# A change to a kernel

A Trainium2 kernel in raw Bass. Each change is traced through the code before it is run; then its result is given, and at the end why.

## The inputs

The reference program's inputs, by name, type and shape:

~~~text
L0_attn_x: float32 [1, 2048, 256]
L0_attn_q_w: float32 [256, 256]
L0_attn_q_b: float32 [256]
L0_attn_k_w: float32 [256, 256]
L0_attn_k_b: float32 [256]
L0_attn_v_w: float32 [256, 256]
L0_attn_v_b: float32 [256]
L0_attn_o_w: float32 [256, 256]
L0_attn_o_b: float32 [256]
L0_ffn_gate_w: float32 [704, 256]
L0_ffn_up_w: float32 [704, 256]
L0_ffn_down_w: float32 [256, 704]
L0_ffn_gate_s: float32 [704]
L0_ffn_up_s: float32 [704]
L0_ffn_down_s: float32 [256]
L0_c: float32 [1, 256]
L0_wmod: float32 [256, 1536]
L1_attn_wq: float32 [256, 256]
L1_attn_bq: float32 [256]
L1_attn_wk: float32 [256, 256]
L1_attn_bk: float32 [256]
L1_attn_wv: float32 [256, 256]
L1_attn_bv: float32 [256]
L1_attn_wo: float32 [256, 256]
L1_attn_bo: float32 [256]
L1_ffn_gate_w: float32 [8, 256]
L1_ffn_shared_wg: float32 [352, 256]
L1_ffn_shared_wu: float32 [352, 256]
L1_ffn_shared_wd: float32 [256, 352]
L1_ffn_exp_wg: float32 [8, 176, 256]
L1_ffn_exp_wu: float32 [8, 176, 256]
L1_ffn_exp_wd: float32 [8, 256, 176]
L1_c: float32 [1, 256]
L1_wmod: float32 [256, 1536]
~~~

## The kernel

This version passes the check below. Parts that the changes do not touch are left out, as marked.

~~~python
import math
from contextlib import ExitStack
import numpy as np
import concourse.bass as bass
from concourse import mybir
F32 = mybir.dt.float32
F16 = mybir.dt.float16
BF16 = mybir.dt.bfloat16
I32 = mybir.dt.int32
U32 = mybir.dt.uint32
ALU = mybir.AluOpType
ACT = mybir.ActivationFunctionType
# ... lines 13 to 18 left out
CH = 512
NCH = T // CH
TPC = CH // P
H = 16
HD = D // H
HG = 4
NG = H // HG
HP = HG // 2
NU = NCH * NG
# ... lines 28 to 48 left out
CAUSAL = (True, False)
LINES = (0, 1, 3, 4)
PRODUCTS = ((0, 0), (0, 1), (1, 0))
ROUTE = ((0, 3 * NT // 4), (3 * NT // 4, NT))
TILES = tuple((2 * (hi - lo) * P + NE * (P - 1)) // P for lo, hi in ROUTE)
# ... lines 54 to 64 left out
def steps_of(y, n):
    return TPC * (n // NG + 1) if CAUSAL[y] else NT
def first_step(y, n):
    return sum(steps_of(y, m) for m in range(n))
S0 = [0, first_step(0, NU), first_step(0, NU) + first_step(1, NU)]
# ... lines 70 to 75 left out
def block_work(y, block):
    n, r, q = block[2], block[4], block[5]
    return 100 + 2 * ((r + 1) * P if CAUSAL[y] and q == n // NG else CH)
def step_work(y, n, k):
    return HG * (60 + CH - (max(0, k - TPC * (n // NG)) * P if CAUSAL[y] else 0))
def spread_blocks(y, queue):
    work = [step_work(y, n, k) * (CHUNK_END.get(k, 1) if y and n and n % NG == 0 else 1) for n in range(NU) for k in range(steps_of(y, n))]
    queue = list(queue)
    given, ready, found = [[] for _ in work], {}, {}
    due = {n: sum(block_work(y, b) for b in queue if b[2] <= n) for n in range(NU)}
    done, target = 0, 0.0
    for s in range(placed_at(y, NU - 1)):
        rates = [(due[n] - target) * work[s] / sum(work[s:placed_at(y, n)]) for n in range(NU) if placed_at(y, n) > s]
# ... lines 89 to 103 left out
def during_attention(y, n, k):
    if not y:
        if k == 1 and NG <= n < 2 * NG:
            return [("load", 0, n - NG)] + [("wp", 0)] * (n == NG)
        s = first_step(0, n) + k - first_step(0, NG)
        more = [("wf", 0, k - 1)] if n == 2 * NG + 1 and 1 <= k < 1 + 2 * KD else []
        more += [("wp", k - 1)] if n == NG and k in (2, 3) else []
        more += [("wd", 0, k - 2)] if n == NG + 2 and 2 <= k < 2 + NC[0] else []
        return more + ([("zero", s // 2)] if s >= 0 and s % 2 == 0 and s // 2 < NTILE else [])
    if (n, k) in ((0, 1), (3, 0)):
        return [("load", 2 + int(n > 0))]
    if n == 1 and k % 2 == 0 and k < 4 * KD:
        return [("wf", 1, k // 2)]
    if n in (5, 6) and NS * (n - 5) + k < NX + NC[1] and k < NS:
        return [("wd", 1, NS * (n - 5) + k)]
    if n == NU - NG and k == 10:
        return [("lg", 0)]
    if n == NU - 2 and k >= 16 - RT_PIECES:
        return [("rt", 0, k - 16 + RT_PIECES)]
    if n == NU - 1 and k == 0:
        return [("px", 0), ("dp", 0, 0)]
    if n == NU - 1 and k < DP_PIECES:
        return [("dp", 0, k)]
    if n == NU - 1:
        return [("sx", 0, k - DP_PIECES)]
    return []
CHUNK_END = {2: 0.5, 3: 0.0, 4: 0.5, 5: 0.5, 6: 0.25}
TOKEN_STEPS = (7, 11, 12, 13)
NX = 2 * NE
NS = 12
RT_PIECES = 6
DP_PIECES = 4
def attention_walk(y, done):
    todo = [[b for b in pairs_of(y, n) if b not in done] for n in range(NU)]
    total = first_step(y, NU)
    first = 6 if todo[0] else 0
    out = todo[0] + [("mp", y, 0)] + todo[1][:2] + [("mt", y, 0), ("place", y, 0)] + todo[1][2:6] if todo[0] else []
    given, ready = spread_blocks(y, todo[1][first:] + [b for part in todo[2:] for b in part])
    for n in range(NU):
        steps = steps_of(y, n)
        for k in range(steps):
            s = first_step(y, n) + k
            work = given[s]
            first, second = ((len(work) + 1) // 2, len(work)) if len(work) < 3 else ((len(work) + 2) // 3, (2 * len(work) + 2) // 3)
            m, j = (n, k - 1) if k else (n - 1, steps_of(y, n - 1) - 1 if n else 0)
            out.append(("sc", y, s, n, k, 0))
            out += work[:first]
            if s:
                out.append(("pv", y, s - 1, m, j, 0))
            if n and n % NG == 0 and k in (3, 4, 5):
                out.append({3: ("oq", y, n // NG - 1), 4: ("sa", 2 * y + 1, n // NG - 1), 5: ("na", 2 * y + 1, n // NG - 1)}[k])
            out.append(("sc", y, s, n, k, 1))
            out += work[first:second]
# ... lines 157 to 163 stand in the diff
                out.append(("ft", y, n - 1))
            if n and n % NG == 0:
                i = n // NG - 1
                if k == 2:
                    out.append(("bt", y, i))
                if k == 3:
                    out.append(("op", y, i))
                if k == 4:
                    out.append(("st", 2 * y + 1, i))
                if k == 5:
                    out.append(("nm", 2 * y + 1, i))
                if k == 6:
                    out.append(("ln", 2 * y + 1, i))
                if k == 7:
                    out.append(("lh", 2 * y + 1, i))
                if k in TOKEN_STEPS and y:
                    out.append(("tk", i, TOKEN_STEPS.index(k)))
            for m in ready.get(s, []):
# ... lines 182 to 188 stand in the diff
    return [[("ft", y, NU - 1)], [("bt", y, i)], [("oq", y, i), ("op", y, i)],
            [("st", 2 * y + 1, i)], [("nm", 2 * y + 1, i)], [("ln", 2 * y + 1, i)]][k]
def early_blocks():
    first = [b for n in range(HG) for b in pairs_of(1, n) if b[5] == 0]
    return first + [b for n in range(HG) for q in range(1, NCH - 1) for b in pairs_of(1, n) if b[5] == q]
def hidden_pair(y, tc, c):
    return [("hg", y, tc, c), ("hid", y, tc, c)]
def down_halves(y, tc):
    return [("dn", y, tc, 0), ("dn", y, tc, 1)]
def ffn0_walk():
    out = []
    early = early_blocks()
    done = []
    loaded = [0]
    def blocks(count):
        for _ in range(count):
            ready = [b for b in early if b[5] < loaded[0]]
            if not ready:
                return
            early.remove(ready[0])
            out.append(ready[0])
            done.append(ready[0])
    for c in range(NC[0]):
        out.extend(hidden_pair(0, 0, c) + (tail(0, c) if c < 5 else []))
    def project_keys(p, count):
        out.append(("qk", 1, p, 1))
        blocks(count)
        out.extend([("ql", 1, p, 1), ("keys", 1, p)])
    def project_rows(p, count):
        out.append(("qk", 1, p, 0))
        blocks(count)
        out.append(("ql", 1, p, 0))
        if p == 0:
            out.append(("rows", 1, 0))
    for tc in range(1, NCH):
        p = tc - 1
        for c in range(NC[0]):
            out.append(("hg", 0, tc, c))
            blocks(1)
            out.append(("hid", 0, tc, c))
            blocks(1)
            if c == 0:
                out += [("dn", 0, p, 0), ("sa", 2, p)]
                if tc > 2:
                    loaded[0] = p
                blocks(2)
                out.append(("dn", 0, p, 1))
                loaded[0] = p
                blocks(2)
# ... lines 238 to 353 left out
IN_SLOT = ("mc", "md", "mg", "mr", "ln", "qk", "v", "max", "mt", "ft", "bt", "oq", "hg", "dm", "dn", "lg", "px", "tx", "gu", "th", "dw")
SUM_BANK = 3
SLOT_BANK = (4, 6, 0, 2, 0, 1, 2, 3, 4, 5)
TILE_SLOTS = {0: (8, 9), 2: (4, 5), 3: (6, 7)}
def slot_family(stage, item):
    if item[0] in ("tx", "gu", "th", "dw"):
# ... lines 360 to 364 left out
    if stage == 2:
        return (0, 1) if item[0] in ("max", "ft", "bt", "oq") or item[0:2] == ("ln", 1) else (2, 3)
# ... lines 367 to 369 left out
def adaln_two_layers(nc, a):
    ctx = ExitStack()
    with ctx:
        def sb(name, shape, dt=F32):
            return ctx.enter_context(nc.sbuf_tensor(name, shape, dt))
        def sem(name):
            return ctx.enter_context(nc.semaphore(name))
# ... lines 377 to 380 left out
        row_region = sb("row_region", [P, 2 * NG * HP * CH // 2])
        probs = sb("probs", [P, 2, HG, CH])
        hT = sb("hT", [P, NCH, KD * CH])
        attn_region = sb("attn_region", [P, 2 * KD * CH])
# ... lines 385 to 393 left out
        out_sb = sb("out_sb", [P, CH])
        rden = sb("rden", [P, TPC, HG])
        mrow_t = sb("mrow_t", [P, CH], F16)
# ... lines 397 to 411 left out
        half = sb("half", [P, TPC])
# ... lines 413 to 429 left out
        rows = row_region[:, 0:NG * HP * CH // 2].bitcast(F16).rearrange("p (g h t) -> p g h t", g=NG, h=HP)
# ... lines 431 to 435 left out
        stage0 = KW + 2 * NC[0] * CH
        SW = KD * CH
        stage = [key_region[:, stage0 + b * SW:stage0 + (b + 1) * SW].bitcast(F16).rearrange("p (f k t) -> p f k t", f=KD, k=2)
                 for b in range(2)]
        hid = [[key_region[:, o + b * n * CH:o + (b + 1) * n * CH].bitcast(F16).rearrange("p (c k t) -> p c k t", c=n, k=2)
# ... lines 441 to 452 left out
        w16_first = [row_region[:, NG * HP * CH // 2 + i * KD * D:NG * HP * CH // 2 + (i + 1) * KD * D].bitcast(F16).rearrange(
            "p (h k n) -> p h k n", h=2, k=KD) for i in range(3)]
        prob_words = probs[:, :, :, :].rearrange("p b h t -> p (b h t)")
# ... lines 456 to 458 left out
        sil = [probs[:, 0, b, :] for b in range(2)]
        utmp = [probs[:, 0, 2 + b, :] for b in range(2)]
        ND = (NC[0], NX + NC[1])
        raw_down = [row_region[:, NG * HP * CH // 2:NG * HP * CH // 2 + NC[0] * D].rearrange("p (c d) -> p c d", c=NC[0]),
# ... lines 463 to 497 left out
        ko = [2 * NC[1] * CH]
# ... lines 499 to 501 left out
        xT = [keys_after(2 * D // 2).bitcast(F16).rearrange("p (h k t) -> p h k t", h=2, k=KD) for b in range(2)]
        gate_x = [keys_after(FE) for b in range(2)]
        hid_x = [keys_after(FE) for b in range(2)]
        half_x = [keys_after(D).bitcast(F16).rearrange("p (c h t) -> p c h t", c=2, h=2) for b in range(2)]
        y_sb = [keys_after(D) for b in range(YB)]
        back = [keys_after(D) for b in range(GB)]
        psum = ctx.enter_context(nc.psum_tensor("psum", [P, 8, CH], F32))
        parts = nc.dram_tensor("parts", (2, 2, D, T), F16, kind="Internal").ap()
        sorted_x = [nc.dram_tensor(f"sorted_x{b}", (TILES[b] * P, 2 * D), F16, kind="Internal").ap() for b in range(2)]
        sorted_y = [nc.dram_tensor(f"sorted_y{b}", (TILES[b] * P, D), F32, kind="Internal").ap() for b in range(2)]
        s_x = [sem(f"x_loaded{tc}") for tc in range(NCH)]
        s_c = sem("c_loaded")
        s_ident = sem("identity_loaded")
        s_const = sem("constants_loaded")
        s_kc = sem("key_constants_loaded")
        s_wmod = [sem(f"modulation_weights_loaded{y}") for y in range(NLAY)]
        s_wattn = sem("attention_weights_loaded")
        s_wraw = sem("second_projection_weights_loaded")
        s_wh = sem("first_projection_weights_high")
        s_wl = sem("first_projection_weights_split")
        s_w16 = sem("second_projection_weights_split")
        s_wffn = [sem(f"ffn_weights_loaded{y}") for y in range(NLAY)]
        s_f16 = sem("ffn_weights_split")
        s_wdown = [sem(f"down_weights_loaded{y}") for y in range(NLAY)]
        s_high = sem("features_high_ready")
        s_low = sem("features_split")
        s_hi = sem("hidden_high_ready")
        s_lo = sem("hidden_low_ready")
        s_dve = sem("vector_chain")
        s_pool = sem("gpsimd_chain")
        s_ce = sem("exp_c_done")
        s_cs = sem("silu_c_spread")
        s_modc = sem("shifts_and_scales_ready")
        s_mod = sem("gates_ready")
        s_wo = sem("output_weights_scaled")
        s_wd = sem("down_weights_scaled")
        s_xb = sem("output_bias_added")
        s_mv = sem("ln_stats_ready")
        s_rstd = sem("ln_rstd_ready")
        s_xh = sem("normed_ready")
        s_fill = [sem(f"slot_filled{b}") for b in range(len(SLOT_BANK))]
        s_free = [sem(f"slot_drained{b}") for b in range(len(SLOT_BANK))]
        s_h = sem("high_part_ready")
        s_part = [sem(f"parts_stored{b}") for b in range(2)]
        s_key = [sem(f"keys_loaded{q}") for q in range(NCH)]
        s_rows = sem("first_chunk_rows_loaded")
        s_row = [sem(f"rows_loaded{g}") for g in range(NG)]
        s_mx = sem("maxima_ready")
        s_mp = sem("max_parts_ready")
        s_mrow = sem("max_rows_placed")
# ... lines 552 to 558 stand in the diff
        s_dp = sem("slots_and_experts_known")
        s_tok = sem("token_rows_ready")
        s_zero = sem("slots_cleared")
        s_sx = [sem(f"rows_scattered{b}") for b in range(2)]
        s_xs = [sem(f"tile_loaded{b}") for b in range(XB)]
        s_gx = sem("tile_gate_ready")
        s_hx = sem("tile_hidden_high_ready")
        s_yx = [sem(f"tile_stored{b}") for b in range(YB)]
        s_back = [sem(f"rows_gathered{b}") for b in range(GB)]
        s_cb = sem("routed_added")
        s_out = sem("output_stored")
        plan = stages()
        walk = [item for stage in plan for item in stage]
        slot, nth, seen = {}, {}, {}
        turn, count = {}, [0] * len(SLOT_BANK)
        first_of, last_before = {}, {}
        for n, items in enumerate(plan):
            used = set()
            for item in items:
                own = ({"hg": "hid", "oq": "op", "dm": "dn"}.get(item[0], item[0]), *item[1:])
                if item[0] in IN_SLOT and own not in slot:
                    family = slot_family(n, item)
                    turn[family] = turn.get(family, -1) + 1
                    b = family[turn[family] % len(family)]
                    count[b] += 1
                    slot[own] = (b, count[b])
                    if b not in used:
                        first_of[own] = n
                    used.add(b)
                elif item[0] == "op":
                    family = slot_family(n, ("oq", *item[1:]))
                    turn[family] = family.index(slot[own][0])
            last_before[n + 1] = tuple(count)
        for item in walk:
            seen[item[0]] = seen.get(item[0], 0) + 1
            nth[item] = seen[item[0]]
        def filled(*item):
            return s_fill[slot[item][0]], slot[item][1]
        def drained(*item):
            return s_free[slot[item][0]], slot[item][1]
        def bank_of(item):
            return SLOT_BANK[slot[item][0]]
        def bank(b):
            return psum[:, b, :]
        def both(b):
            return psum[:, b:b + 2, :].rearrange("p a n -> p (a n)")
        def rows_loaded(y, n):
            i, g = n // NG, n % NG
            if i == 0:
                return s_rows, 128 * (y + 1)
            return s_row[g], 128 * i if y == 0 else 128 * (NCH - 1) + 96 * i
        def parts_stored(y, tc, side):
            k = nth["qk", y, tc, side]
# ... lines 612 to 614 left out
        def split_of(q, tc):
            return s_low, nth["lh", q, tc]
# ... lines 617 to 622 left out
        def _(sp):
# ... lines 624 to 664 left out
            def store_parts(y, tc, side):
                k = nth["qk", y, tc, side]
                sp.wait_ge(*drained("qk", y, tc, side))
                for f in range(KD):
                    sp.dma_start(parts[side, :, f * P:(f + 1) * P, tc * CH:(tc + 1) * CH].rearrange("k f t -> f k t"),
                                 stage[(k - 1) % 2][:, f, :, :]).then_inc(s_part[(k - 1) % 2], 16)
            def first_row_constants(y):
                for par in range(2):
                    sp.dma_start(rows[64 * par:64 * par + C0, :, :, :].rearrange("p g h t -> p (g h) t"),
                                 a[f"row_const{y}"][:, :, 0:CH]).then_inc(s_rows, 16)
            def load_first_rows(y):
# ... lines 676 to 678 left out
                for par in range(2):
                    for k, part in enumerate(ROW_PARTS):
                        src = parts[0, part, :, 0:CH].rearrange("(h r c) t -> r c h t", r=2, c=HD)[par]
                        lo = 64 * par + C0 + HD * k
                        sp.dma_start(rows[lo:lo + HD, :, :, :].rearrange("p g h t -> p (g h) t"), src).then_inc(s_rows, 16)
            def load_rows(y, n):
                i, g = n // NG, n % NG
                sp.wait_ge(*parts_stored(y, i, 0))
                sp.wait_ge(s_e, HG * (S0[y] + first_step(y, n - NG + 1)))
                for par in range(2):
                    if y == 0:
                        sp.dma_start(rows[64 * par:64 * par + C0, g, :, :],
                                     a[f"row_const{y}"][:, 0:HP, i * CH:(i + 1) * CH]).then_inc(s_row[g], 16)
                    for k, part in enumerate(ROW_PARTS):
                        src = parts[0, part, g * GF:(g + 1) * GF, i * CH:(i + 1) * CH].rearrange(
                            "(h r c) t -> r c h t", r=2, c=HD)[par]
                        lo = 64 * par + C0 + HD * k
                        sp.dma_start(rows[lo:lo + HD, g, :, :], src).then_inc(s_row[g], 16)
            def load_keys(y, q):
                sp.wait_ge(*parts_stored(y, q, 1))
                if y and q == 0:
                    sp.wait_ge(s_e, HG * S0[1])
                tok = slice(q * CH, (q + 1) * CH)
                for par in range(2):
                    for k, part in enumerate(COL_PARTS):
                        src = parts[1, part, :, tok].rearrange("(h r c) t -> r c h t", r=2, c=HD)[par]
                        lo = 64 * par + C0 + HD * k
                        sp.dma_start(keys[lo:lo + HD, :, tok], src).then_inc(s_key[q], 16)
            def place_maximum(y, n):
                sp.wait_ge(*drained("mt", y, n))
                for h in range(HG):
                    lo = 64 * (h % 2) + M0
                    sp.dma_start(rows[lo:lo + 2, n % NG, h // 2, :], mrow_t[32 * h:32 * h + 2, :]).then_inc(s_mrow, 16)
            def load_x(tc):
                sp.dma_start(x_sb[:, tc * TPC:(tc + 1) * TPC, :],
                             a["x"][tc * CH:(tc + 1) * CH, :].rearrange("(t p) d -> p t d", p=P)).then_inc(s_x[tc], 16)
# ... lines 715 to 737 left out
            for it in walk:
# ... lines 739 to 774 left out
                elif it[0] == "ca" and it[2] and it[1] < 2 * TPC:
                    sp.wait_ge(s_cb, nth[it])
# ... lines 777 to 784 left out
        def _(pool):
# ... lines 786 to 790 left out
            def reciprocal_root(q, tc):
                j = nth["st", q, tc] - 1
# ... lines 793 to 798 left out
                nc.gpsimd.tensor_tensor(rstd[:, j % 2, :], vare[:, :], half[:, :], ALU.pow).then_inc(s_rstd, 1)
# ... lines 800 to 806 left out
            def add_bias(y, tc):
                pool.wait_ge(s_xh, nth["nm", 2 * y, tc])
# ... lines 809 to 859 left out
            def token_rows(tc, r):
                j = nth["nm", 3, tc] - 1
# ... lines 862 to 875 left out
            def max_halves(item):
                u = item[1] * NU + item[2]
                pool.wait_ge(s_mx, u + 1)
                if u:
                    pool.wait_ge(*filled("mt", (u - 1) // NU, (u - 1) % NU))
# ... lines 881 to 883 left out
            def scatter_rows(b, m):
                lo, hi = ROUTE[b]
                t, c = lo + m // 2, m % 2
                pool.wait_ge(s_zero, 16 * NTILE)
                pool.wait_ge(s_tok, hi // TPC)
# ... lines 889 to 891 left out
            def gather_rows(item):
                t, c = item[1:]
                k, b = nth[item] - 1, int(item[1] >= ROUTE[1][0])
# ... lines 895 to 901 left out
            def low_features(item):
                q, tc = item[1:]
                pool.wait_ge(s_high, nth[item])
# ... lines 905 to 907 left out
            def low_hidden(item):
                y, tc, c = item[1:]
                k, f = nth[item], fsize(y, c)
                pool.wait_ge(s_hi, k)
                nc.gpsimd.tensor_tensor(hid[y][tc % 2][0:f, c, 1, :], utmp[k % 2][0:f, :], hid[y][tc % 2][0:f, c, 0, :],
                                        ALU.subtract).then_inc(s_lo, 1)
            link(nc.gpsimd.memset(half[:, :], -0.5))
            pace = None
            for it in walk:
                if it[0] == "sc":
                    pace = s_p, HG * (S0[it[1]] + it[2])
                elif it[0] == "hg":
                    pace = s_g, nth[it]
                elif it[0] in ("hid", "gu", "dw"):
                    pace = filled(*it)
                if it[0] == "st":
                    reciprocal_root(*it[1:])
                elif it[0] == "ws":
                    low_weights()
                elif it[0] == "wo":
                    scale_wo(it[1])
                elif it[0] == "xb":
                    add_bias(*it[1:])
                elif it[0] == "wp":
                    split_projection(it[1])
                elif it[0] == "wf":
                    split_ffn(*it[1:])
                elif it[0] == "wd":
                    split_down(*it[1:])
                elif it[0] == "mp":
                    max_halves(it)
                elif it[0] == "lh":
                    low_features(it)
                elif it[0] == "hh" and it[1] == 0:
                    low_hidden(it)
                elif it[0] == "tk":
                    token_rows(*it[1:])
                elif it[0] == "sx":
                    pool.wait_ge(*pace)
                    scatter_rows(*it[1:])
                elif it[0] == "cb":
                    pool.wait_ge(*pace)
                    gather_rows(it)
        @block.tensor
        def _(pe):
            def open_slot(item):
                b, k = slot[item]
                if k >= 2:
                    pe.wait_ge(s_free[b], k - 1)
# ... lines 957 to 963 stand in the diff
                    if b == m and first_of.get(item) == 6:
                        for k in tiles:
                            pe.wait_ge(s_free[k], count[k])
                return bank_of(item)
            def modulation_gates(item):
                y = item[1]
                b = open_slot(item)
                for i, col in enumerate((2, 5)):
                    for k in range(KD):
                        mm = pe.matmul(bank(b)[:, i * D:(i + 1) * D], csb[:, y * KD + k, :],
                                       wmod[y][:, k, col * D:(col + 1) * D], start=(k == 0), stop=(k == KD - 1))
                mm.then_inc(filled(*item)[0], 1)
            def modulation_lines(item):
                y = item[1]
                b = open_slot(item)
                pe.wait_ge(s_cs, 1)
                pe.wait_ge(s_wmod[y], 16)
                for k in range(KD):
                    for j, part in enumerate(LINES):
                        mm = pe.matmul(bank(b)[32 * j:32 * j + 32, 0:D], csb[:, y * KD + k, 0:32],
                                       wmod[y][:, k, part * D:(part + 1) * D], start=(k == 0), stop=(k == KD - 1))
                mm.then_inc(filled(*item)[0], 1)
            def modulation_columns(item):
                y = item[1]
                b = open_slot(item)
                pe.wait_ge(*drained("mc", y))
                for c in range(KD):
                    mm = pe.transpose(bank(b)[:, c * P:(c + 1) * P], mod_lines[:, c * P:(c + 1) * P], ident[:, :])
                mm.then_inc(filled(*item)[0], 1)
            def modulation_rows(item):
                b = open_slot(item)
                for i, col in enumerate((4, 3)):
                    for k in range(KD):
                        mm = pe.matmul(bank(b)[:, i * D:(i + 1) * D], csb[:, KD + k, :], wmod[1][:, k, col * D:(col + 1) * D],
                                       start=(k == 0), stop=(k == KD - 1))
                mm.then_inc(filled(*item)[0], 1)
            def ln(item):
                q, tc = item[1:]
                b = open_slot(item)
                pe.wait_ge(s_xh, nth["nm", q, tc])
                for c in range(KD):
                    for t in range(TPC):
                        mm = pe.transpose(bank(b + c)[:, t * P:(t + 1) * P], xh[:, xh_buf(q, tc), t, c * P:(c + 1) * P], ident[:, :])
                mm.then_inc(filled(*item)[0], 1)
            def halves_of(y):
                if y:
                    pe.wait_ge(s_wattn, 208)
                    pe.wait_ge(s_w16, 1)
                else:
                    pe.wait_ge(s_wl, 1)
                return w16 if y else w16_first
            def project(item):
# ... lines 1016 to 1025 left out
                else:
                    wh = halves_of(y)[side]
                    pe.wait_ge(s_high, nth["lh", 2 * y, tc])
# ... lines 1029 to 1058 left out
            def max_pair(item):
                y, n, hp, r, q = item[1:]
                i, g = n // NG, n % NG
                b = open_slot(item)
                pe.wait_ge(*rows_loaded(y, n))
                pe.wait_ge(s_key[q], 96 * (y + 1))
                pe.wait_ge(s_kc, 64)
                last = CAUSAL[y] and q == i
                w = (r + 1) * P if last else CH
                for par in range(2):
                    at = slice(64 * par, 64 * par + KM)
                    mm = pe.matmul(bank(b + par)[:, 0:w], rows[at, g, hp, r * P:(r + 1) * P],
                                   keys[at, g * HP + hp, q * CH:q * CH + w], start=True, stop=not last)
                if last:
                    for z in range(2):
                        for par in range(2):
                            at = slice(64 * par, 64 * par + 64)
                            mm = pe.matmul(bank(b + par)[:, w - P:w], eye2[at, z, :], neg_m[at, z, :], start=False, stop=(z == 1))
                mm.then_inc(filled(*item)[0], 1)
            def max_transpose(item):
                b = open_slot(item)
                pe.wait_ge(s_mp, nth["mp", item[1], item[2]])
                for r in range(TPC):
                    mm = pe.matmul(bank(b)[:, r * P:(r + 1) * P], mp[:, r * HG:(r + 1) * HG, :].rearrange("p h c -> p (h c)"),
                                   identh[:, :], start=True, stop=True)
                mm.then_inc(filled(*item)[0], 1)
            def scores(y, s, n, jt, hp):
                i, g = n // NG, n % NG
                if jt == 0 and hp == 0:
                    pe.wait_ge(s_mrow, 64 * (y * NU + n + 1))
                if s == 0 and hp == 0:
                    for b in (2, 3):
                        pe.wait_ge(s_free[b], last_before[2 * y + 1][b])
                off = max(0, jt - TPC * i) * P if CAUSAL[y] else 0
                diag = CAUSAL[y] and jt >= TPC * i
                e = HG * (S0[y] + s) + 2 * hp
                for par in range(2):
                    if e + par >= 3:
                        pe.wait_ge(s_p, e + par - 2)
                    at = slice(64 * par, 64 * par + KS)
                    mm = pe.matmul(bank((e + par) % 3)[:, off:CH], keys[at, g * HP + hp, jt * P:(jt + 1) * P],
                                   rows[at, g, hp, off:CH], start=True, stop=not diag)
                    if not diag:
                        mm.then_inc(s_e, 1)
                if diag:
                    for z in range(2):
                        for par in range(2):
                            at = slice(64 * par, 64 * par + 64)
                            mm = pe.matmul(bank((e + par) % 3)[:, off:off + P], eye2[at, z, :], neg_e[at, z, :],
                                           start=False, stop=(z == 1))
                            if z == 1:
                                mm.then_inc(s_e, 1)
# ... lines 1111 to 1133 stand in the diff
            def back_transpose(item):
                y, i = item[1:]
                b = open_slot(item)
                pe.wait_ge(*drained("ft", y, NG * i + NG - 1))
                for f in range(KD):
                    for t in range(TPC):
                        mm = pe.transpose(bank(b + f)[:, t * P:(t + 1) * P], attn_n[:, t, f * P:(f + 1) * P], ident[:, :])
                mm.then_inc(filled(*item)[0], 1)
            def output(item, z):
                y, i = item[1:]
                if z == 0:
                    open_slot(item)
                    pe.wait_ge(*drained("bt", y, i))
                    pe.wait_ge(s_wo, y + 1)
                for t in range(2 * z, 2 * z + 2):
                    for f in range(KD):
                        mm = pe.matmul(both(bank_of(item))[:, t * D:(t + 1) * D], attn_t[:, f, t * P:(t + 1) * P], w_o[:, f, :],
                                       start=(f == 0), stop=(f == KD - 1))
                if z:
                    mm.then_inc(filled(*item)[0], 1)
            def gate(item):
                y, tc, c = item[1:]
                b = open_slot(("hid", y, tc, c))
                f = fsize(y, c)
                pe.wait_ge(s_f16, y + 1)
                pe.wait_ge(*split_of(2 * y + 1, tc))
                for m, (u, v) in enumerate(PRODUCTS):
                    for d in range(KD):
                        mm = pe.matmul(psum[0:f, b, :], up_gate[y][0][:, u, d, FB[y] + c * P:FB[y] + c * P + f], hT16[tc][:, v, d, :],
                                       start=(m + d == 0), stop=(m + d == len(PRODUCTS) + KD - 2))
                mm.then_inc(s_g, 1)
            def up(item):
                y, tc, c = item[1:]
                f, b = fsize(y, c), bank_of(item)
                for m, (u, v) in enumerate(PRODUCTS):
                    for d in range(KD):
                        mm = pe.matmul(psum[0:f, b + 1, :], up_gate[y][1][:, u, d, FB[y] + c * P:FB[y] + c * P + f], hT16[tc][:, v, d, :],
                                       start=(m + d == 0), stop=(m + d == len(PRODUCTS) + KD - 2))
                mm.then_inc(filled(*item)[0], 1)
            def down_product(item, tiles):
                y, tc, z = item[1:]
                b = bank_of(item)
                low = [nth["hh", y, tc, c] for c in range(NC[y])]
                if 0 in tiles:
                    open_slot(item)
                    pe.wait_ge(s_wd, y + 1)
                    pe.wait_ge(s_lo, max(low[:-1]))
                for r in tiles:
                    tok = slice((2 * z + r) * P, (2 * z + r + 1) * P)
# ... lines 1183 to 1191 left out
            def logits(item):
                lo, hi = ROUTE[item[1]]
                b = open_slot(item)
                pe.wait_ge(*split_of(3, hi // TPC - 1))
                for t in range(lo, hi):
                    tok = slice(t % TPC * P, (t % TPC + 1) * P)
# ... lines 1198 to 1202 left out
            def prefixes(item):
                lo, hi = ROUTE[item[1]]
                n = hi - lo
# ... lines 1206 to 1248 left out
            for it in walk:
# ... lines 1250 to 1269 left out
                elif it[0] == "pv":
                    values(*it[1:])
                elif it[0] == "ft":
# ... lines 1273 to 1283 left out
                elif it[0] == "dn":
                    down_product(it, (1,) if ("dm", *it[1:]) in nth else (0, 1))
# ... lines 1286 to 1302 left out
        def _(act):
            act.wait_ge(s_c, 16)
            nc.scalar.activation(ce[:, :], c_sb[:, :], ACT.Exp, scale=-1.0).then_inc(s_ce, 1)
            def ln(item):
                q, tc = item[1:]
                y = q // 2
                b = bank_of(item)
                act.wait_ge(s_modc, y + 1)
                act.wait_ge(*filled(*item))
                dst = hT32[:, tc, :, :] if (q, tc) == (0, 0) else mod_t[xh_buf(q, tc)]
                for c in range(KD):
                    i = 4 * (q % 2) + c
                    ins = nc.scalar.activation(dst[:, c, :], bank(b + c), ACT.Identity,
                                               bias=modc[:, y, i:i + 1], scale=modc[:, y, i + 2:i + 3])
                ins.then_inc(drained(*item)[0], 1)
            def high_weights():
                act.wait_ge(s_wattn, 128)
                for w, wh in zip((w_row, w_col, w_v), w16_first):
                    ins = nc.scalar.activation(wh[:, 0, :, :], w[:, :, :], ACT.Identity)
                ins.then_inc(s_wh, 1)
            def high_features(item):
                q, tc = item[1:]
                act.wait_ge(*drained("ln", q, tc))
                if q:
                    act.wait_ge(*(filled("v", q // 2, tc) if q % 2 else filled(*last_hid(tc))))
                for c in range(KD):
                    ins = nc.scalar.activation(hT16[tc][:, 0, c, :], mod_t[xh_buf(q, tc)][:, c, :], ACT.Identity)
                ins.then_inc(s_high, 1)
            def high_parts(item):
                y, tc, side = item[1:]
                k = nth[item]
                act.wait_ge(*filled(*item))
                if k > 2:
                    act.wait_ge(s_part[(k - 1) % 2], 32 * ((k - 1) // 2))
                for f in range(KD):
                    nc.scalar.activation(stage[(k - 1) % 2][:, f, 0, :], bank(bank_of(item) + f), ACT.Identity,
                                         bias=(b_row, b_col)[side][:, f:f + 1]).then_inc(s_h, 1)
            def exps(y, s, n, jt, hp):
                i = n // NG
                off = max(0, jt - TPC * i) * P if CAUSAL[y] else 0
                if s == 0 and y == 0 and hp == 0:
                    act.wait_ge(s_mod, NLAY)
                if S0[y] + s >= 2 and hp == 0:
                    act.wait_ge(s_pv, S0[y] + s - 1)
                for par in range(2):
                    e = HG * (S0[y] + s) + 2 * hp + par
                    act.wait_ge(s_e, e + 1)
                    nc.scalar.activation(probs[:, (S0[y] + s) % 2, 2 * hp + par, off:CH], psum[:, e % 3, off:CH],
                                         ACT.Exp, scale=SCALES[y]).then_inc(s_p, 1)
            def copy_maximum(item):
                act.wait_ge(*filled(*item))
                if nth[item] > 1:
# ... lines 1355 to 1366 stand in the diff
                if i:
                    act.wait_ge(*split_of(2 * y + 1, i - 1))
                elif y:
                    act.wait_ge(*split_of(2, NCH - 1))
                else:
                    act.wait_ge(*split_of(0, NCH - 1))
                nc.scalar.activation(attn_t[:, :, :].rearrange("p k t -> p (k t)"), both(bank_of(item)), ACT.Identity).then_inc(
                    drained(*item)[0], 1)
            def silu(item):
                y, tc, c = item[1:]
                k, f = nth[item], fsize(y, c)
                act.wait_ge(s_g, k)
                if k > 2:
                    act.wait_ge(*drained(*[it for it in walk if it[0] == "hid"][k - 3]))
                nc.scalar.activation(sil[k % 2][0:f, :], psum[0:f, bank_of(("hid", y, tc, c)), :], ACT.Silu,
                                     scale=gate_s[0:f, c:c + 1] if y == 0 else 1.0).then_inc(s_sil, 1)
            def high_hidden(item):
                y, tc, c = item[1:]
                k, f = nth[item], fsize(y, c)
                act.wait_ge(*drained("hid", y, tc, c))
                if tc >= 2:
                    act.wait_ge(*filled("dn", y, tc - 2, 1))
                nc.scalar.activation(hid[y][tc % 2][0:f, c, 0, :], utmp[k % 2][0:f, :], ACT.Identity).then_inc(s_hi, 1)
            def tile_gate(item):
                j = item[1]
                act.wait_ge(*filled(*item))
                if j >= 2:
                    act.wait_ge(*drained("gu", j - 2))
                nc.scalar.activation(gate_x[j % 2], bank(bank_of(item))[:, 0:FE], ACT.Silu).then_inc(s_gx, 1)
            def tile_hidden_high(item):
                j = item[1]
                act.wait_ge(*filled(*item))
                if j >= 2:
                    act.wait_ge(*filled("dw", j - 2))
                nc.scalar.activation(half_x[j % 2][0:HF, :, 0, :], bank(bank_of(item))[0:HF, 0:2 * P].rearrange("p (c t) -> p c t", c=2),
                                     ACT.Identity).then_inc(s_hx, 1)
            def tile_out(item):
                j = item[1]
                act.wait_ge(*filled(*item))
                if j >= YB:
                    act.wait_ge(s_yx[j % YB], 16 * (j // YB))
                nc.scalar.activation(y_sb[j % YB], bank(bank_of(item))[:, 0:D], ACT.Identity).then_inc(drained(*item)[0], 1)
            def router_exp(item):
                lo, hi = ROUTE[item[1]]
                act.wait_ge(*filled(*item))
                act.wait_ge(s_f16, 2)
                if item[1]:
                    act.wait_ge(s_dp, item[1])
                nc.scalar.activation(r_s[:, 0:hi - lo, :], bank(bank_of(item))[:, lo * NE:hi * NE].rearrange("p (t e) -> p t e", e=NE),
                                     ACT.Exp, scale=-1.0).then_inc(drained(*item)[0], 1)
            for it in walk:
# ... lines 1418 to 1429 left out
                elif it[0] == "oc":
# ... lines 1431 to 1446 left out
        def _(dve):
# ... lines 1448 to 1453 left out
            def silu_of_c():
                link(V.memset(mp[:, :, :], 0.0))
                link(V.memset(v_sb[:, :, :, HD], 1.0))
                link(V.memset(bank(SUM_BANK), 0.0))
# ... lines 1458 to 1502 left out
            def stats_of(q, tc):
                j = nth["st", q, tc] - 1
                if ("sa", q, tc) not in nth:
# ... lines 1506 to 1516 left out
            def normed_two(q, tc, z):
                j = nth["nm", q, tc] - 1
# ... lines 1519 to 1533 left out
            def normed(q, tc):
                if ("na", q, tc) not in nth:
                    normed_two(q, tc, 0)
                normed_two(q, tc, 1).then_inc(s_xh, 1)
            def low_parts(item):
                y, tc, side = item[1:]
                k = nth[item]
# ... lines 1541 to 1569 left out
            def add_attention(item):
                y, i = item[1:]
                dve.wait_ge(s_xb, nth["xb", y, i])
# ... lines 1573 to 1575 left out
            def add_ffn(item):
# ... lines 1577 to 1580 left out
                if y and tc >= 2:
                    dve.wait_ge(s_cb, max(nth[it] for it in walk if it[0] == "ca" and it[1] // TPC == tc))
                tiles = x_sb[:, TPC * tc + 2 * z:TPC * tc + 2 * z + 2, :].rearrange("p t d -> p (t d)")
                V.tensor_tensor(tiles, bank(bank_of(item)), tiles, ALU.add).then_inc(drained(*item)[0], 1)
            def reduce_pair(item):
                y, n, hp, r, q = item[1:]
                last = CAUSAL[y] and q == n // NG
                w = (r + 1) * P if last else CH
# ... lines 1589 to 1593 left out
            def max_parts(item):
# ... lines 1595 to 1598 left out
                u = y * NU + n
# ... lines 1600 to 1602 left out
            def hidden(item):
                y, tc, c = item[1:]
                k, f, b = nth[item], fsize(y, c), bank_of(item)
# ... lines 1606 to 1615 left out
            def low_hidden(item):
                y, tc, c = item[1:]
                k, f = nth[item], fsize(y, c)
# ... lines 1619 to 1621 left out
            def router(part, piece):
# ... lines 1623 to 1638 left out
                elif piece == 3:
                    total, inverse = r_sum[:, 0:n], r_inv[:, 0:n]
                    link(V.tensor_scalar(w, rank, 2.0, None, ALU.is_lt))
                    link(V.tensor_tensor(w, w, score, ALU.mult))
                    link(V.tensor_reduce(total, w, AX.X, ALU.add))
                    link(V.tensor_scalar(total, total, 1e-20, None, ALU.add))
                    link(V.reciprocal(inverse, total))
# ... lines 1646 to 1661 left out
            def dispatch(part, piece):
                lo, hi = ROUTE[part]
                n, tiles = hi - lo, TILES[part]
# ... lines 1665 to 1684 left out
                else:
# ... lines 1686 to 1689 left out
                    link(V.tensor_copy(idx[:, c * NT + lo:c * NT + hi], col))
                    link(V.tensor_tensor(prod, d_sel[c][:, 0:n, :], r_w[:, 0:n, :], ALU.mult))
                    ins = V.tensor_reduce(wsel[:, c * NT + lo:c * NT + hi], prod, AX.X, ALU.add)
# ... lines 1693 to 1714 left out
            def add_routed(item):
                t, c = item[1:]
                k = nth[item] - 1
                dve.wait_ge(s_back[k % GB], 16 * in_buffer(k, GB))
                if c:
                    dve.wait_ge(s_cb, nth["ca", t, 0])
# ... lines 1721 to 1724 left out
            for it in walk:
# ... lines 1726 to 1751 left out
                elif it[0] == "ft":
# ... lines 1753 to 1834 left out
~~~

## The check

Each version is built for the chip and then run in the instruction-level simulator with its race detector on. The run must end, and the outputs must be finite and agree with the reference within bounds. A version can fail by a data race, a semaphore race, a deadlock, NaN or inf, wrong values, a read of memory that it has not written, or a refusal by the build. The simulator fills memory that was never written with NaN and refuses most reads of bytes that still belong to an earlier tile. The race detector takes semaphore waits and drains, with what follows from them, as order. Queue order serves between TensorE's matmuls and transposes, except in the row-tile case below; on another engine it does not order a compute instruction's write after an earlier compute instruction's read, whatever the distance. It also counts as data races, when nothing orders them, two engines on one PSUM bank and 32-partition quadrant, reads included; two matmuls from different row tiles of one tiling mode into one bank and quadrant; and two Pool instructions in which different Q7 cores both read or both write the same 16 partitions, the cores being counted from each operand's start partition. A wait on an engine's compute instruction covers its earlier compute instructions. Most reads of SBUF or PSUM bytes last written under another tensor's name are refused, padding included.

## Change 1, to the kernel above

~~~diff
--- before.py
+++ after.py
@@ -157,7 +157,7 @@
             if s:
                 out.append(("pv", y, s - 1, m, j, 1))
             if s and k == 0:
-                out.append(("oc", y, n - 1))
+                out += [("oc", y, n - 1, z) for z in range(2)]
             if k == 0 and n and n + 3 < NU:
                 out.append(("rows", y, n + 3))
             if k == 1 and n:
@@ -182,7 +182,7 @@
                 out += [("mt", y, m), ("place", y, m)]
             out += work[second:]
             out += during_attention(y, n, k)
-    out += [("pv", y, total - 1, NU - 1, steps_of(y, NU - 1) - 1, z) for z in range(2)] + [("oc", y, NU - 1)]
+    out += [("pv", y, total - 1, NU - 1, steps_of(y, NU - 1) - 1, z) for z in range(2)] + [("oc", y, NU - 1, z) for z in range(2)]
     return out
 def tail(y, k):
     i = NCH - 1
@@ -552,7 +552,7 @@
         s_e = sem("scores_ready")
         s_p = sem("probs_ready")
         s_pv = sem("probs_used")
-        s_oc = sem("attn_copied")
+        s_oc = sem("attn_halves_copied")
         s_g = sem("gate_product")
         s_sil = sem("silu_ready")
         s_ro = sem("routing_summed")
@@ -957,7 +957,7 @@
                 if b in (2, 3) and first_of.get(item) in (2, 4):
                     y = first_of[item] // 2 - 1
                     pe.wait_ge(s_p, HG * S0[y + 1])
-                    pe.wait_ge(s_oc, NU * (y + 1))
+                    pe.wait_ge(s_oc, 2 * NU * (y + 1))
                 for m, tiles in TILE_SLOTS.items():
                     if b in tiles and item in first_of:
                         pe.wait_ge(s_free[m], last_before[5][m])
@@ -1111,23 +1111,23 @@
             def values(y, s, n, jt, z):
                 i, g = n // NG, n % NG
                 off = max(0, jt - TPC * i) * P if CAUSAL[y] else 0
-                lo, hi = (max(off, z * CH // 2), (z + 1) * CH // 2) if jt else (0, CH * (1 - z))
+                lo, hi = max(off, z * CH // 2), (z + 1) * CH // 2
                 if z == 0:
                     pe.wait_ge(s_p, HG * (S0[y] + s + 1))
                 if jt == 0 and z == 0:
                     pe.wait_ge(*drained("v", y, (NCH - 1) if not CAUSAL[y] else i))
-                    if y * NU + n:
-                        pe.wait_ge(s_oc, y * NU + n)
+                if jt == 0 and y * NU + n:
+                    pe.wait_ge(s_oc, 2 * (y * NU + n) - 1 + z)
                 if lo < hi:
                     for h in range(HG):
                         mm = pe.matmul(psum[32 * h:32 * h + VW, SUM_BANK, lo:hi], v_sb[:, jt, g * HG + h, :],
-                                       probs[:, (S0[y] + s) % 2, h, lo:hi], start=(jt == 0),
+                                       probs[:, (S0[y] + s) % 2, h, lo:hi], start=(jt == 0 and z == 0),
                                        stop=(z == 1 and jt == steps_of(y, n) - 1))
-                    if z == 1 or jt == 0:
+                    if z == 1:
                         mm.then_inc(s_pv, 1)
             def sums_transpose(item):
                 b = open_slot(item)
-                pe.wait_ge(s_oc, nth["oc", item[1], item[2]])
+                pe.wait_ge(s_oc, 2 * (item[1] * NU + item[2] + 1))
                 for t in range(TPC):
                     mm = pe.transpose(bank(b)[:, t * P:(t + 1) * P], out_sb[:, t * P:(t + 1) * P], ident[:, :])
                 mm.then_inc(filled(*item)[0], 1)
@@ -1355,12 +1355,13 @@
                     act.wait_ge(s_mrow, 64 * (nth[item] - 1))
                 nc.scalar.activation(mrow_t[:, :], bank(bank_of(item)), ACT.Identity).then_inc(drained(*item)[0], 1)
             def copy_out(item):
-                y, n = item[1:]
+                y, n, z = item[1:]
+                u = y * NU + n
                 act.wait_ge(s_pv, S0[y] + first_step(y, n + 1))
-                if nth[item] > 1:
-                    u = nth[item] - 2
-                    act.wait_ge(*filled("ft", u // NU, u % NU))
-                nc.scalar.activation(out_sb[:, :], bank(SUM_BANK), ACT.Identity).then_inc(s_oc, 1)
+                if u:
+                    act.wait_ge(*filled("ft", (u - 1) // NU, (u - 1) % NU))
+                half = slice(z * CH // 2, (z + 1) * CH // 2)
+                nc.scalar.activation(out_sb[:, half], bank(SUM_BANK)[:, half], ACT.Identity).then_inc(s_oc, 1)
             def copy_features(item):
                 y, i = item[1:]
                 act.wait_ge(*filled(*item))
~~~

### Trace

1. The hunks, in order.
- `attention_walk`, loop: one `("oc", y, n - 1)` item becomes two, with `z` in 0, 1.
- `attention_walk`, end: the same for unit `NU - 1`.
- `s_oc` gets a new name and now counts two per unit.
- `open_slot`: the `s_oc` wait becomes `2 * NU * (y + 1)`.
- `values`: step `jt == 0` is split into columns 0:256 and 256:512 of `SUM_BANK` (bank 3, `CH = 512`); the `s_oc` wait becomes `2 * (y * NU + n) - 1 + z`; `start` is set only for `jt == 0 and z == 0`; `s_pv` is raised only at `z == 1`.
- `sums_transpose`: the `s_oc` wait becomes `2 * (item[1] * NU + item[2] + 1)`.
- `copy_out`: two ScalarE activations, each copying 256 columns of bank 3 to `out_sb`, each raising `s_oc` by 1; a local `half`.

2. Numbers. `H = 16` and `HG = 4` give `NG = 4`. `HG` matmuls write partitions `32 * h:32 * h + VW`, so head h sits in quadrant h of bank 3 and all four quadrants are written. Let u = `y * NU + n`. ScalarE is the only engine that raises `s_oc` in the printed lines. The z = 0 copy of unit u brings it to 2u + 1 and the z = 1 copy to 2u + 2.

3. The walk and `nth`. Does anything still look up a three-element `"oc"` key? The printed lookup `nth["oc", item[1], item[2]]` is removed, and `copy_out` unpacks `y, n, z = item[1:]`. `"oc"` is not in `IN_SLOT`, so no slot turn moves. The dispatch after `elif it[0] == "oc":` is left out. The local `half` is a slice inside `copy_out` and does not rebind the SBUF tensor `half` that GpSimd reads.

4. `s_pv` count. Before the change, step `jt == 0` raised it at z = 0 and had an empty range (0, 0) at z = 1. Now every step raises it at z = 1, provided `lo < hi`. The largest `off` is 3 × 128 = 384, so `lo = max(384, 256) = 384 < 512`. At `jt == 0`, `off = max(0, 0 - TPC * i) * P = 0`, giving (0, 256) and (256, 512). The count stays one per step, so `act.wait_ge(s_pv, S0[y] + s - 1)` and `act.wait_ge(s_pv, S0[y] + first_step(y, n + 1))` keep their meaning. The increment sits on the last matmul of the step, which covers the z = 0 reads of `probs` as well.

5. The written-bits. Does the z = 1 half of `jt == 0`, now without `start`, add onto the previous unit's sums? The Trainium skill, page "PSUM — Partial Sum Buffer", states that a first matmul clears the bits over the whole 2 KiB bank on the quadrants it writes and leaves the data, and that a later matmul without the flag overwrites where the bit is clear. The z = 0 matmul of head h clears bank 3 in quadrant h and sets bits on columns 0:256. Whether the four heads leave each other's bits alone depends on `VW` being at most 32; its line is left out, and the stride of 32 is unchanged. The z = 1 matmuls find columns 256:512 clear and overwrite. From `jt = 1` on both halves accumulate. The values are right when the order holds.

6. `sums_transpose` and `open_slot`. For u = 0 the transpose waits for `s_oc >= 2`, both halves of `out_sb`. For a middle unit u = 5 it waits for 12 = 2·5 + 2. For the last unit of layer y it waits for `2 * NU * (y + 1)`, the same figure as `open_slot`, and that is the total after the layer's last copy. Both waits are reachable and cover every read of bank 3.

7. `out_sb` reuse. Both halves of unit u wait on `filled("ft", (u - 1) // NU, (u - 1) % NU)`, the transposes that read the previous contents. The old index `nth[item] - 2` equalled u − 1, so the write stays behind the read. The new operands are fp32 slices of PSUM and SBUF, 256 columns wide, legal for ScalarE.

8. Deadlock. At k = 0 of unit n the walk emits the last `pv` of unit n − 1, then both `oc` items. At k = 1 it emits `pv(y, s - 1, n, 0, 0)`, `pv(..., 1)` and then `ft` of n − 1. The copies of unit u − 1 need `s_pv` from matmuls earlier on the TensorE queue and `ft` of u − 2, emitted one unit before. Neither depends on the `jt == 0` matmuls of unit u. No cycle forms through these waits.

9. The new `s_oc` wait in `values`. For u = 0 no wait is issued, as no copy precedes. For u = 1, z = 0: `pe.wait_ge(s_oc, 2 * 1 - 1 + 0)` is `s_oc >= 1`, met by the first half-copy of unit 0. The matmuls then write `psum[32 * h:32 * h + VW, SUM_BANK, 0:256]`. The second half-copy of unit 0, `bank(SUM_BANK)[:, half]` with columns 256:512 on all 128 partitions, is the one that raises `s_oc` to 2. For u = 5 the wait is 9 and the second copy gives 10. For the last unit u = 2·NU − 1 the gap is again one. At z = 1 the wait is 2u, so the same bytes are never written before they are read. The question is whether the z = 0 matmuls can run beside the second half-copy in the same bank.

10. Does another wait order them? The z = 0 call also has `pe.wait_ge(s_p, HG * (S0[y] + s + 1))`, with s the first step of unit n. That needs all four exps of step s. In the walk at k = 0 the order is `sc(s, 0)`, `sc(s, 1)`, then the two `oc` items. So on ScalarE those exps stand before both copies, and a wait on them covers only earlier instructions. The TensorE items between include `sc(y, s + 1, n, 1, 0)` and blocks of `work`. In `scores`, with base B = `HG * (S0[y] + s)`, e = B + 4 and the waits are `s_p >= B + 2` and `B + 3`, again exps of step s. `drained("v", ...)` belongs to the value projection, not to these copies. A block from `given[s]` waits on `s_free`, rows and keys. A later item that reuses the slot of an `mt` item could wait for it to be drained by `copy_maximum` after the copies, but `mt` appears only at steps in `ready`, not at every unit boundary. `ft` of n − 1, which waits for 2u, comes after both `pv` calls.

11. What that leaves. The exps of `sc(s + 1, 0)` that follow the copies raise `s_p` to B + 5 and B + 6. TensorE first waits for B + 5 in `sc(s + 1, 1)` (e = B + 6, par = 1), after `pv(..., 0)`. So the TensorE write of columns 0:256 and the ScalarE read of columns 256:512 are in bank 3, in the same four quadrants, with no wait between them. The same PSUM page states that two engines on one bank and quadrant collide even at disjoint columns, and that guarding must go by bank and quadrant rather than by address. The check counts such a pair as a data race. The `start` of those matmuls also clears the bits over the columns still being read, though that leaves the data.

12. Weighing. Counts, written-bits, `out_sb` reuse and reachability of waits close in steps 4 to 8. The missing order of steps 9 to 11 lies in the wait value itself, so it holds on every schedule and recurs at unit boundaries, 2·NU − 1 of them, with only occasional `mt` items able to mask one. It should be met near the start of the first attention layer, at u = 1 or soon after, ahead of any output comparison. The forecast is a reported PSUM bank conflict on `SUM_BANK` between the z = 0 value matmuls and the second half-copy.

Verdict before the run: it fails with a data race (chance of passing: 5 in 100).

### Result

The version failed with a data race.

~~~text
PsumBankConflict: PSUM bank conflict (core 0): PE WRITE(psum) and the earlier Activation READ(psum) both use PSUM bank 3, partitions 0-31, and nothing orders them: the earlier instruction is Activation instruction #78 and engine PE is only synchronized with Activation instructions through #77.
Prior Instruction I-21878 : ACT Activation wait:S[slot_filled0]>=21 out=[dt.float32@out_sb_set+256:[[512, 128], [1, 256]]] in=[dt.float32@psum_set+1792:[[4096, 128], [1, 256]], 0, 1, 0] func=ActivationFunctionType.Identity  update:S[attn_halves_copied]++1
Current Instruction I-3203 :  PE Matmult wait:S[attn_halves_copied]>=3 out=[dt.float32@psum_set+1536:[[4096, 17], [1, 256]]] in=[dt.float32@probs_set:[[4096, 128], [1, 256]], dt.float32@v_region_set+136:[[4352, 128], [1, 17]]] start_tensor_calc=True stop_tensor_calc=False tile_size=(128, 32) tile_position=(0, 0) 
~~~

## Trying a fix

Steps 9 to 11 found it: PE's `attn_halves_copied>=3` is 2u - 1 at u = 2, reaching Activation #77, while #78 still reads bank 3, partitions 0-31. The halves must own separate quadrants; splitting copies by partition keeps the early start, which waiting for 2u would lose.

~~~diff
--- before.py
+++ after.py
@@ -1117,8 +1117,8 @@
                 if jt == 0 and z == 0:
                     pe.wait_ge(*drained("v", y, (NCH - 1) if not CAUSAL[y] else i))
-                if jt == 0 and y * NU + n:
-                    pe.wait_ge(s_oc, 2 * (y * NU + n) - 1 + z)
                 if lo < hi:
                     for h in range(HG):
+                        if jt == 0 and z == 0 and h % (HG // 2) == 0 and y * NU + n:
+                            pe.wait_ge(s_oc, 2 * (y * NU + n) - 1 + h // (HG // 2))
                         mm = pe.matmul(psum[32 * h:32 * h + VW, SUM_BANK, lo:hi], v_sb[:, jt, g * HG + h, :],
                                        probs[:, (S0[y] + s) % 2, h, lo:hi], start=(jt == 0 and z == 0),
@@ -1361,6 +1361,6 @@
                 if u:
                     act.wait_ge(*filled("ft", (u - 1) // NU, (u - 1) % NU))
-                half = slice(z * CH // 2, (z + 1) * CH // 2)
-                nc.scalar.activation(out_sb[:, half], bank(SUM_BANK)[:, half], ACT.Identity).then_inc(s_oc, 1)
+                half = slice(z * P // 2, (z + 1) * P // 2)
+                nc.scalar.activation(out_sb[half, :], bank(SUM_BANK)[half, :], ACT.Identity).then_inc(s_oc, 1)
             def copy_features(item):
                 y, i = item[1:]
~~~

Heads 0 and 1 write quadrants 0 and 1 after 2u - 1; heads 2 and 3 write quadrants 2 and 3 after 2u. The second copy reads only partitions 64-127, so no shared quadrant is left unordered. `start` at z = 0 clears only each head's quadrant. Counts and the full waits of `sums_transpose` and `open_slot` stay. The small new risks are operands starting at partition 64 and a fault that the early stop hid. Chance of passing: 91 in 100.

The patched version passed the check.

The run confirms that the split by partition leaves no unordered pair in bank 3; a chip was not tried. The patch cures the fault: heads 0 and 1 may still start beside the second copy, while heads 2 and 3 wait for it. It gives up the column halves of `copy_out` and the separate wait at z = 1, which queue order behind heads 2 and 3 makes unnecessary.

## Why change 1 failed

The Trainium skill, page "PSUM — Partial Sum Buffer", decides the case: two engines must not use one bank and quadrant at once, whatever the columns, while different quadrants of one bank may be used together.

Before the change one activation read the whole bank, and `pe.wait_ge(s_oc, y * NU + n)` covered it.

A chip would be harmed where the two overlap: that page reports a collision error and wrong data for the reader.

The trace in hindsight. Step 9 found the gap of one count; steps 10 and 11 showed that the `s_p` waits do not close it. The report came at u = 2, within step 12's "u = 1 or soon after"; what ordered u = 1 is not shown, since the lines of `spread_blocks` that place the blocks are left out. Step 12's count of 2·NU − 1 open boundaries, with only `mt` items able to mask one, is too high. At u = NU the `("ft", 0, NU - 1)` item that `ffn0_walk` takes from `tail` has already made TensorE wait for `s_oc >= 2 * NU`, so that boundary is closed. At most 2·NU − 2 can be open, and the short wait value alone does not make each of them a race. Step 10's list of what `given[s]` and `ready` hold rested on those left-out lines, and step 3 on the left-out `"oc"` dispatch. The message gives 17 output partitions, settling step 5's doubt that `VW` is at most 32. The patched version keeps the split `lo, hi`, `start=(jt == 0 and z == 0)` and two counts per unit, so steps 4 to 6 hold in the simulator.

To carry over. When the copy out of a PSUM bank is split into halves with a count each, check that the next matmul into any column of a bank and quadrant waits for the last copy that reads that quadrant: disjoint columns of one bank still collide, while halves that lie in different quadrants do not.
